# Shared-expert look-ahead ahead of the expert slot loop cut from two chunks to one, with the PE hand-over and the final combine schedule rearranged

A Trainium2 kernel in raw Bass, reviewed for correctness before it was run.

## The reference

~~~python
import numpy as np
import jax
import jax.numpy as jnp
def _softmax(x, axis=-1):
    return jax.nn.softmax(x, axis=axis)
def _gelu(x):
    return jax.nn.gelu(x, approximate=True)
def _silu(x):
    return jax.nn.silu(x)
def _sigmoid(x):
    return jax.nn.sigmoid(x)
def _layernorm(x, axis=-1, eps=1e-05):
    m = jnp.mean(x, axis=axis, keepdims=True)
    v = jnp.var(x, axis=axis, keepdims=True)
    return (x - m) / jnp.sqrt(v + eps)
def _scatter_add(tgt, idx, src, axis=0):
    return tgt.at[idx].add(src)
def _segment_sum(src, seg, n):
    return jax.ops.segment_sum(src, seg, n)
kernel_name = 'mk_decoder_preln_d1_seqx_r8_2707fd'
def setup_inputs(seed: int=0):
    np.random.seed(seed)
    _w = jnp.asarray
    def _rec_inputs():
        import jax
        import jax.numpy as jnp
        _rk = jax.random.key(seed)
        x = -0.0002928 + 1 * jax.random.normal(jax.random.fold_in(_rk, 1), (16, 128, 256), jnp.float32)
        _lenS = 128 - jax.random.randint(jax.random.fold_in(_rk, 7), (16,), 0, max(1, 128 // 4) + 1, jnp.int32)
        _lenS2 = 128 - jax.random.randint(jax.random.fold_in(_rk, 8), (16,), 0, max(1, 128 // 4) + 1, jnp.int32)
        fside_S2_0 = -0.00337071 + 1.01897 * jax.random.normal(jax.random.fold_in(_rk, 11), (128,), jnp.float32)
        _ctx_2048P = jax.random.normal(jax.random.fold_in(_rk, 12), (16, 16, 256), jnp.float32)
        _ctx_2048c = jax.random.dirichlet(jax.random.fold_in(_rk, 512), 0.3 * jnp.ones((16,), jnp.float32), (16, 128))
        _ctx_2048t = jnp.einsum('bsk,bkd->bsd', _ctx_2048c, _ctx_2048P)
        _ctx_2048t = _ctx_2048t * jax.lax.rsqrt(jnp.mean(jnp.square(_ctx_2048t)) + 1e-12) * 0.953939
        ctx_2048 = 0.000675642 + 1.00031 * (_ctx_2048t + 0.3 * jax.random.normal(jax.random.fold_in(_rk, 612), (16, 128, 256), jnp.float32))
        return (x, fside_S2_0, ctx_2048)
    x, fside_S2_0, ctx_2048 = _rec_inputs()
    def _L0_attn_setup():
        import jax, jax.numpy as jnp
        import numpy as np
        import math
        N_HEADS, D_MODEL, D_HEAD = (16, 256, 128)
        BATCH, SEQ = (4, 256)
        ROPE_THETA = 10000.0
        def _rope_cos_sin(seq_len, head_dim, dtype=jnp.float32):
            inv_freq = 1.0 / ROPE_THETA ** (jnp.arange(0, head_dim, 2, dtype=jnp.float32) / head_dim)
            m = jnp.arange(seq_len, dtype=jnp.float32)
            freqs = jnp.outer(m, inv_freq)
            return (jnp.cos(freqs).astype(dtype), jnp.sin(freqs).astype(dtype))
        def _apply_rope(x, cos, sin):
            x1 = x[..., 0::2]
            x2 = x[..., 1::2]
            cos = cos[None, :, None, :]
            sin = sin[None, :, None, :]
            r1 = x1 * cos - x2 * sin
            r2 = x1 * sin + x2 * cos
            out = jnp.stack([r1, r2], axis=-1)
            return out.reshape(x.shape)
        key = jax.random.key(seed)
        ks = jax.random.split(key, 9)
        std = 0.02
        return {'normalized_resid_pre': jax.random.normal(ks[0], (BATCH, SEQ, D_MODEL), jnp.float32), 'W_Q': jax.random.normal(ks[1], (N_HEADS, D_MODEL, D_HEAD), jnp.float32) * std, 'b_Q': jnp.zeros((N_HEADS, D_HEAD), jnp.float32), 'W_K': jax.random.normal(ks[2], (N_HEADS, D_MODEL, D_HEAD), jnp.float32) * std, 'b_K': jnp.zeros((N_HEADS, D_HEAD), jnp.float32), 'W_V': jax.random.normal(ks[3], (N_HEADS, D_MODEL, D_HEAD), jnp.float32) * std, 'b_V': jnp.zeros((N_HEADS, D_HEAD), jnp.float32), 'W_O': jax.random.normal(ks[4], (N_HEADS, D_HEAD, D_MODEL), jnp.float32) * std, 'b_O': jnp.zeros((D_MODEL,), jnp.float32)}
    _L0_attn_all = _L0_attn_setup()
    _L0_attn_in = {k: v for k, v in _L0_attn_all.items() if k in ('W_Q', 'b_Q', 'W_K', 'b_K', 'W_V', 'b_V', 'W_O', 'b_O')}
    del _L0_attn_all
    def _L0_xattn_setup():
        import jax, jax.numpy as jnp
        import numpy as np
        key = jax.random.key(seed)
        ks = jax.random.split(key, 5)
        B, D, L, NH = (2, 128, 256, 8)
        H = D // NH
        return {'v': jax.random.normal(ks[0], (B, D, L), jnp.float32), 'k': jax.random.normal(ks[1], (H, L), jnp.float32) * 0.1, 'bias': jax.random.normal(ks[2], (D,), jnp.float32), 'x1': jax.random.normal(ks[3], (B, D, L), jnp.float32), 'x2': jax.random.normal(ks[4], (B, D, L), jnp.float32), 'num_heads': NH}
    _L0_xattn_all = _L0_xattn_setup()
    _L0_xattn_in = {k: v for k, v in _L0_xattn_all.items() if k in ('k',)}
    del _L0_xattn_all
    def _L0_ffn_setup():
        import jax, jax.numpy as jnp
        import numpy as np
        B, S, H = (4, 128, 256)
        E, K, I, SI = (16, 4, 176, 704)
        def _silu_mul(gu, inter):
            return jax.nn.silu(gu[:, :inter]) * gu[:, inter:]
        key = jax.random.key(seed)
        ks = jax.random.split(key, 7)
        s = 0.02
        return {'hidden_states': jax.random.normal(ks[0], (B, S, H), jnp.float32), 'gate_w': jax.random.normal(ks[1], (E, H), jnp.float32) * s, 'expert_gate_up': jax.random.normal(ks[2], (E, 2 * I, H), jnp.float32) * s, 'expert_down': jax.random.normal(ks[3], (E, H, I), jnp.float32) * s, 'shared_gate_up': jax.random.normal(ks[4], (2 * SI, H), jnp.float32) * s, 'shared_down': jax.random.normal(ks[5], (H, SI), jnp.float32) * s, 'shared_gate_vec': jax.random.normal(ks[6], (1, H), jnp.float32) * s}
    _L0_ffn_all = _L0_ffn_setup()
    _L0_ffn_in = {k: v for k, v in _L0_ffn_all.items() if k in ('gate_w', 'expert_gate_up', 'expert_down', 'shared_gate_up', 'shared_down', 'shared_gate_vec')}
    del _L0_ffn_all
    return {'x': x, 'fside_S2_0': fside_S2_0, 'ctx_2048': ctx_2048, 'L0_attn_W_Q': _L0_attn_in['W_Q'], 'L0_attn_b_Q': _L0_attn_in['b_Q'], 'L0_attn_W_K': _L0_attn_in['W_K'], 'L0_attn_b_K': _L0_attn_in['b_K'], 'L0_attn_W_V': _L0_attn_in['W_V'], 'L0_attn_b_V': _L0_attn_in['b_V'], 'L0_attn_W_O': _L0_attn_in['W_O'], 'L0_attn_b_O': _L0_attn_in['b_O'], 'L0_xattn_k': _L0_xattn_in['k'], 'L0_ffn_gate_w': _L0_ffn_in['gate_w'], 'L0_ffn_expert_gate_up': _L0_ffn_in['expert_gate_up'], 'L0_ffn_expert_down': _L0_ffn_in['expert_down'], 'L0_ffn_shared_gate_up': _L0_ffn_in['shared_gate_up'], 'L0_ffn_shared_down': _L0_ffn_in['shared_down'], 'L0_ffn_shared_gate_vec': _L0_ffn_in['shared_gate_vec']}
def reference(x, fside_S2_0, ctx_2048, L0_attn_W_Q, L0_attn_b_Q, L0_attn_W_K, L0_attn_b_K, L0_attn_W_V, L0_attn_b_V, L0_attn_W_O, L0_attn_b_O, L0_xattn_k, L0_ffn_gate_w, L0_ffn_expert_gate_up, L0_ffn_expert_down, L0_ffn_shared_gate_up, L0_ffn_shared_down, L0_ffn_shared_gate_vec):
    import jax
    import jax.numpy as jnp
    def _L0_attn_ref(normalized_resid_pre, W_Q, b_Q, W_K, b_K, W_V, b_V, W_O, b_O):
        import jax, jax.numpy as jnp
        import numpy as np
        import math
        N_HEADS, D_MODEL, D_HEAD = (16, 256, 128)
        BATCH, SEQ = (4, 256)
        ROPE_THETA = 10000.0
        def _rope_cos_sin(seq_len, head_dim, dtype=jnp.float32):
            inv_freq = 1.0 / ROPE_THETA ** (jnp.arange(0, head_dim, 2, dtype=jnp.float32) / head_dim)
            m = jnp.arange(seq_len, dtype=jnp.float32)
            freqs = jnp.outer(m, inv_freq)
            return (jnp.cos(freqs).astype(dtype), jnp.sin(freqs).astype(dtype))
        def _apply_rope(x, cos, sin):
            x1 = x[..., 0::2]
            x2 = x[..., 1::2]
            cos = cos[None, :, None, :]
            sin = sin[None, :, None, :]
            r1 = x1 * cos - x2 * sin
            r2 = x1 * sin + x2 * cos
            out = jnp.stack([r1, r2], axis=-1)
            return out.reshape(x.shape)
        x = normalized_resid_pre
        T = x.shape[1]
        d_head = W_Q.shape[-1]
        Q = jnp.einsum('btc,ncd->btnd', x, W_Q) + b_Q
        K = jnp.einsum('btc,ncd->btnd', x, W_K) + b_K
        V = jnp.einsum('btc,ncd->btnd', x, W_V) + b_V
        cos, sin = _rope_cos_sin(T, d_head, x.dtype)
        Q = _apply_rope(Q, cos, sin)
        K = _apply_rope(K, cos, sin)
        scores = jnp.einsum('bqnd,bknd->bnqk', Q, K) / math.sqrt(d_head)
        causal = jnp.tril(jnp.ones((T, T), dtype=bool))
        scores = jnp.where(causal[None, None], scores, -jnp.inf)
        probs = jax.nn.softmax(scores, axis=-1)
        z = jnp.einsum('bnqk,bknd->bqnd', probs, V)
        out = jnp.einsum('bqnd,ndm->bqm', z, W_O) + b_O
        return out
    def _L0_xattn_ref(v, k, bias, x1, x2, num_heads):
        import jax, jax.numpy as jnp
        import numpy as np
        B, D, L = v.shape
        H = D // num_heads
        fft_size = 2 * L
        vr = v.reshape(B, H, num_heads, L)
        x1r = x1.reshape(B, H, num_heads, L)
        x2r = x2.reshape(B, H, num_heads, L)
        kv = vr[:, :, :, None, :] * x2r[:, :, None, :, :]
        k_f = jnp.fft.rfft(k.astype(jnp.float32), n=fft_size)
        y = jnp.fft.irfft(jnp.fft.rfft(kv, n=fft_size) * k_f[None, :, None, None, :], n=fft_size)[..., :L]
        skip = bias.astype(jnp.float32).reshape(H, num_heads)[None, :, :, None, None]
        y = y + kv * skip
        out = jnp.einsum('bhijl,bhil->bhjl', y, x1r)
        return out.reshape(B, D, L)
    def _L0_ffn_ref(hidden_states, gate_w, expert_gate_up, expert_down, shared_gate_up, shared_down, shared_gate_vec):
        import jax, jax.numpy as jnp
        import numpy as np
        B, S, H = (4, 128, 256)
        E, K, I, SI = (16, 4, 176, 704)
        def _silu_mul(gu, inter):
            return jax.nn.silu(gu[:, :inter]) * gu[:, inter:]
        orig_shape = hidden_states.shape
        x = hidden_states.reshape(-1, H)
        router_logits = x @ gate_w.T
        routing_probs = jax.nn.softmax(router_logits.astype(jnp.float32), axis=-1)
        topk_w, topk_idx = jax.lax.top_k(routing_probs, K)
        topk_w = topk_w / topk_w.sum(axis=-1, keepdims=True)
        topk_w = topk_w.astype(x.dtype)
        combine = (jax.nn.one_hot(topk_idx, E, dtype=x.dtype) * topk_w[..., None]).sum(1)
        shared = _silu_mul(x @ shared_gate_up.T, SI) @ shared_down.T
        shared = shared * jax.nn.sigmoid(x @ shared_gate_vec.T)
        def step(acc, ew):
            w_gu, w_d, cw = ew
            h = _silu_mul(x @ w_gu.T, I)
            return (acc + h @ w_d.T * cw[:, None], None)
        acc0 = jnp.zeros_like(x)
        sparse, _ = jax.lax.scan(step, acc0, (expert_gate_up, expert_down, combine.T))
        return (shared + sparse).reshape(orig_shape)
    x = x + _L0_attn_ref(_layernorm(x, axis=-1), L0_attn_W_Q, L0_attn_b_Q, L0_attn_W_K, L0_attn_b_K, L0_attn_W_V, L0_attn_b_V, L0_attn_W_O, L0_attn_b_O)
    x = x + _L0_xattn_ref(_layernorm(x, axis=-1), L0_xattn_k, fside_S2_0, ctx_2048, ctx_2048, 8)
    x = x + _L0_ffn_ref(_layernorm(x, axis=-1), L0_ffn_gate_w, L0_ffn_expert_gate_up, L0_ffn_expert_down, L0_ffn_shared_gate_up, L0_ffn_shared_down, L0_ffn_shared_gate_vec)
    return x
_drawn_inputs = setup_inputs
def setup_inputs(seed=0):
    import zlib
    import numpy as np
    out = dict(_drawn_inputs(seed))
    spreads = {'L0_attn_b_Q': (0.0, 0.8),
     'L0_attn_b_K': (0.0, 0.8),
     'L0_attn_b_V': (0.0, 0.1),
     'L0_attn_b_O': (0.0, 0.1)}
    factors = {'L0_attn_W_Q': 8.0,
     'L0_attn_W_K': 8.0,
     'L0_ffn_gate_w': 8.0,
     'L0_ffn_expert_gate_up': 8.0,
     'L0_ffn_expert_down': 8.0,
     'L0_ffn_shared_gate_up': 8.0,
     'L0_ffn_shared_down': 8.0,
     'L0_ffn_shared_gate_vec': 8.0}
    for name, (base, spread) in spreads.items():
        noise = np.random.default_rng([zlib.crc32(name.encode()), seed]).standard_normal(out[name].shape)
        drawn = base * np.exp(spread * noise) if base else spread * noise
        out[name] = jnp.asarray(drawn.astype(out[name].dtype))
    for name, factor in factors.items():
        out[name] = (out[name] * factor).astype(out[name].dtype)
    return out
~~~

## The kernel before

This version passed the check below.

Parts that the change does not touch are left out, as marked.

~~~python
import numpy as np
import concourse.bass as bass
from concourse import mybir
from contextlib import ExitStack
F32 = mybir.dt.float32
F32R = mybir.dt.float32r
ALU = mybir.AluOpType
ACT = mybir.ActivationFunctionType
AX = mybir.AxisListType
BATCH, SEQ, D = 16, 128, 256
HEADS, DH = 16, 128
PAIRS = HEADS // 2
GB = 4
GROUPS = BATCH // GB
GT = GB * SEQ
CH = D // 128
PW = 6 * 128
QE, QO, KE, KO, VV = 0, 128, 256, 384, 512
EPS = 1e-5
SCALE = float(DH) ** -0.5
MASKED = -1e30
WRING = 3
W_AT = [p % WRING for p in range(PAIRS)]
W_USES = [W_AT.count(i) for i in range(WRING)]
W_NTH = [W_AT[:p].count(W_AT[p]) for p in range(PAIRS)]
W_BEFORE = [max(q for q in range(p + PAIRS) if W_AT[q % PAIRS] == W_AT[p]) for p in range(PAIRS)]
RANKS = 8
FILTERS = SEQ // RANKS
EXPERTS, TOPK, INTER, SHARED = 16, 4, 176, 704
IREST = INTER - 128
SBLK = 2 * SHARED // 128
SCH = (SHARED + 127) // 128
SLAST = SHARED - 128 * (SCH - 1)
LG = EXPERTS + 2
TOKENS = BATCH * SEQ
SLOTS = (TOKENS * TOPK + EXPERTS * 127) // 128
EROWS = TOKENS + 128
ROWS = EXPERTS * EROWS + 128
PARTS = 4
XW = D + 2 * TOPK + 1
TOKEN_AT = D + 2 * TOPK
FAR = 100000.0
YBUFS = 3
AHEAD = 2
SUMS = 3
LAST_SUMS = [(SLOTS + i) % SUMS for i in range(SUMS)]
CROSS_AT = 130980
POOL_KV = 12
SUM_ORDER = (3, 0, 1, 2)
TURNS = ((0, True), (1, True), (0, False), (2, True), (3, True), (1, False))
TURN_AT = (2, 2, 0, 1, 0, 1)
TURN_OF = {True: (0, 1, 3, 4), False: (2, 5)}
SHARED_OF = (0, 2, 1, 3)
SHARED_AT = (0, 1, 1, 0)
def gus_part(q):
    return slice(q * SBLK * 128 // PARTS, (q + 1) * SBLK * 128 // PARTS)
def gus_parts(i):
    return -(-min(2 * i + 2, SBLK) * PARTS // SBLK)
EARLY = EXPERTS // 2
PARTS_DOWN = EXPERTS // GB
def by_dma(t):
    return PAIRS <= t < PAIRS * GROUPS - 2
def dma_before(t):
    return min(max(t - PAIRS, 0), PAIRS * (GROUPS - 1) - 2)
def pe_before(t):
    return t - dma_before(t)
def wo_pair(q):
    return (q - 2) % PAIRS
def shared_bank(k, i):
    return (i + (SLOTS if k == GROUPS - 1 and i >= AHEAD else 0)) % 2
def comb_at(nth, j):
    return GROUPS * nth + SUM_ORDER.index(j) + 1
U16 = mybir.dt.uint16
U32 = mybir.dt.uint32
I32 = mybir.dt.int32
BF16 = mybir.dt.bfloat16
def decoder(nc, x_in, wqkv_in, bqk_in, bv_in, wo_in, bo_in, trig_in, mask_in, ident_in,
            ctx_in, ctxt_in, skip_in, toep_in, same_in, gate_in, gue_in, gus_in, down_in, down2_in, downs_in,
            count_in, route_in, out):
    rows_dram = nc.dram_tensor("xs", (ROWS, XW), F32, kind="Internal").ap()
    sums_dram = [nc.dram_tensor(f"sums{i}", (TOKENS + 128, D), F32, kind="Internal").ap() for i in range(SUMS)]
    w_dram = nc.dram_tensor("w_dram", (PAIRS, 2, 128, CH, PW), F32, kind="Internal").ap()
    wo_dram = nc.dram_tensor("wo_dram", (PAIRS, 2, 128, 2, D), F32, kind="Internal").ap()
    prob_dram = nc.dram_tensor("prob_dram", (2, 2, GB * SEQ * 2, SEQ), U16, kind="Internal").ap()
    with ExitStack() as ctx:
        def sb(name, shape, dt=F32, c=ctx):
            return c.enter_context(nc.sbuf_tensor(name, shape, dt))
        def bank(name):
            return ctx.enter_context(nc.psum_tensor(name, [128, 512], F32))
        def sem(name):
            return ctx.enter_context(nc.semaphore(name))
        banks = [bank(f"bank{i}") for i in range(8)]
        x = sb("x", [128, BATCH, D])
        ident = sb("ident", [128, 128])
        stats = sb("stats", [128, BATCH, 6])
        mv = sb("mv", [128, BATCH, 2])
        rstd = sb("rstd", [128, BATCH])
        var = sb("var", [128, BATCH])
        newton = sb("newton", [128, BATCH])
        warm = sb("warm", [128, 1])
        gate = sb("gate", [128, CH, LG])
        gate_both = sb("gate_both", [128, CH, 2 * LG], F32R)
        gate_hi, gate_lo = gate_both[:, :, 0:LG], gate_both[:, :, LG:2 * LG]
        count = sb("count", [128, 2, 128], BF16)
        route = sb("route", [128, 3 * EXPERTS + 2 + BATCH + 1])
        iota = route[:, 0:EXPERTS]
        ebase = route[:, EXPERTS:2 * EXPERTS]
        tiles128 = route[:, 2 * EXPERTS:3 * EXPERTS]
        slot_n = route[:, 3 * EXPERTS:3 * EXPERTS + 1]
        slot_row = route[:, 3 * EXPERTS + 1:3 * EXPERTS + 2]
        at = 3 * EXPERTS + 2
        token_id = route[:, at:at + BATCH]
        spare_id = route[:, at + BATCH:at + BATCH + 1]
        diag = sb("diag", [128, 128], BF16)
        slot_e = sb("slot_e", [128, 128])
        match = sb("match", [128, 2, TOPK])
        found = sb("found", [128, SLOTS])
        token_at = sb("token_at", [128, SLOTS], U32)
        logit = sb("logit", [128, BATCH, LG])
        top = sb("top", [128, BATCH, 8])
        topi = sb("topi", [128, GB, 8], U32)
        topf = sb("topf", [128, GB, 8])
        hit = [sb(f"hit{i}", [128, GB, TOPK, EXPERTS], BF16) for i in range(2)]
        place = sb("place", [128, GB, TOPK, EXPERTS])
        chosen = sb("chosen", [128, GB, EXPERTS], BF16)
        run = sb("run", [128, BATCH + 1, EXPERTS], BF16)
        pos = sb("pos", [128, GB, EXPERTS])
        destf = sb("destf", [128, GB, TOPK])
        dest = sb("dest", [128, BATCH * TOPK], U32)
        expw = sb("expw", [128, BATCH, TOPK + 1])
        wsum = sb("wsum", [128, BATCH])
        weight = sb("weight", [128, BATCH, TOPK])
        share = sb("share", [128, BATCH])
        cnt = sb("cnt", [128, EXPERTS])
        ntile = sb("ntile", [128, EXPERTS])
        ends = sb("ends", [128, EXPERTS])
        before = sb("before", [128, EXPERTS])
        skipped = sb("skipped", [128, EXPERTS])
        slot = sb("slot", [128, 2])
        table = sb("table", [2, 128], I32)
        tails = sb("tails", [128, EXPERTS], I32)
        tctx = ExitStack()
        w_hi = sb("w_hi", [128, WRING, CH, PW], F32R, tctx)
        w_lo = sb("w_lo", [128, WRING, CH, PW], F32R, tctx)
        xt_hi = sb("xt_hi", [128, CH, GT], F32R, tctx)
        xt_lo = sb("xt_lo", [128, CH, GT], F32R, tctx)
        xhat = sb("xhat", [128, GB, D], c=tctx)
        trig = sb("trig", [128, 2, GB, SEQ], c=tctx)
        raw = [sb(f"raw{i}", [128, PW], c=tctx) for i in range(2)]
# ... lines 150 to 230 left out
        gctx = ExitStack()
        ys = [sb(f"ys{j}", [128, SUMS, GB, D], c=gctx) for j in range(GROUPS)]
        gctx.close()
        gue_lo = sb("gue_lo", [128, EXPERTS, CH, 2 * INTER], F32R, ectx)
# ... lines 235 to 352 left out
        xe_loaded = [sem(f"xe_loaded{i}") for i in range(4)]
        y_stored = [sem(f"y_stored{i}") for i in range(SUMS)]
        diag_ready, spread, spread_taken, matched, id_ready = [sem(n) for n in ("diag_ready", "spread", "spread_taken", "matched", "id_ready")]
        ys_loaded = [[sem(f"ys_loaded{i}_{j}") for j in range(GROUPS)] for i in range(SUMS)]
        sums_zero = sem("sums_zero")
        block = ctx.enter_context(nc.Block())
# ... lines 359 to 368 left out
        def _(sp):
# ... lines 370 to 448 left out
            for g in range(1, GROUPS):
                for p in range(PAIRS):
# ... lines 451 to 464 left out
                    if g > 1 and p == 3:
                        sp.wait_ge(y_taken, FILTERS * (g - 1))
                        sp.dma_start(c_t[:], ctxt_in[g - 1]).then_inc(ctxt_loaded, 16)
                    if g == 1 and p >= PAIRS - SUMS:
                        rows = sums_dram[p - PAIRS + SUMS].rearrange("(n p) d -> p n d", p=128)
                        sp.dma_start(rows, zeros[:, 0:D].unsqueeze(1).to_broadcast([128, TOKENS // 128 + 1, D])).then_inc(sums_zero, 16)
                    if p == 5:
# ... lines 472 to 485 left out
            sp.wait_ge(zero_filled, 16)
            sp.wait_ge(sums_zero, 16 * SUMS)
            for part in range(4):
                e = slice(part * EXPERTS // 4, (part + 1) * EXPERTS // 4)
# ... lines 490 to 511 left out
            for i in LAST_SUMS:
                sp.wait_ge(y_stored[i], 16 * len(range(i, SLOTS, SUMS)))
                for j in SUM_ORDER:
                    rows = sums_dram[i][0:TOKENS, :].rearrange("(p n) d -> p n d", n=BATCH)
                    sp.dma_start(ys[j][:, i], rows[:, j * GB:(j + 1) * GB, :]).then_inc(ys_loaded[i][j], 16)
            for j in (0, 3, 1, 2):
                if j < GROUPS - 1:
                    sp.wait_ge(comb_done, comb_at(SUMS - 1, j))
                for b in (GB * j, GB * j + 2):
                    if j == GROUPS - 1:
# ... lines 522 to 524 left out
        SMALL = 5 * 16
        @block.tensor
        def _(pe):
# ... lines 528 to 711 left out
            def shared_gate(k, i):
# ... lines 713 to 719 left out
                if n > 1:
                    pe.wait_ge(sg_done, n - 1)
                    if i == 1:
                        pe.wait_ge(hm_done, n - 1)
                if k == GROUPS - 1 and AHEAD <= i < AHEAD + 2:
                    pe.wait_ge(eh_done, SLOTS - 1 + i - AHEAD)
                shared_block(2 * i, banks[2 + shared_bank(k, i)], q).then_inc(gate_ready, 1)
            def shared_rise(k, i):
# ... lines 728 to 730 left out
                if n == 1:
                    pe.wait_ge(zt_taken, 2 * PAIRS * GROUPS)
                if k == GROUPS - 1 and AHEAD <= i < AHEAD + 2:
                    pe.wait_ge(eht_taken, SLOTS - 1 + i - AHEAD)
                    pe.wait_ge(rest_lo_done, SLOTS - 1 + i - AHEAD)
                elif n > 1:
                    pe.wait_ge(hm_done, n - 1)
                shared_block(2 * i + 1, banks[4 + shared_bank(k, i)], q).then_inc(upb_ready, 1)
            def shared_up(k, i):
                shared_gate(k, i)
                if i < SCH - 1:
# ... lines 742 to 884 left out
            attention(step)
            def shared_down(k, i):
                n = k * SCH + i
                pe.wait_ge(hm_done, n + 1)
# ... lines 889 to 905 left out
                if s >= 2:
                    pe.wait_ge(eh_lo_done, s - 1)
                for c in range(CH):
                    last = nc.tensor.transpose(banks[s % 2][:, c * 128:(c + 1) * 128],
                                               xe[s % 4][:, c * 128:(c + 1) * 128], ident[:])
                last.then_inc(et_ready, 1)
            def slot_up(s, e):
                pe.wait_ge(eh_lo_done, s + 1)
                if s >= 2:
                    pe.wait_ge(eh_done, s - 1)
                product3(banks[2 + s % 2][:, 0:2 * INTER],
                         [(xe_hi[s % 2][:, c, :], xe_lo[s % 2][:, c, :],
                           gue_hi[:, e, c, :].rearrange("p a n -> p (a n)"),
                           gue_lo[:, e, c, :].rearrange("p a n -> p (a n)"))
                          for c in range(CH)]).then_inc(eup_ready, 1)
            def slot_turn(s):
                pe.wait_ge(eh_done, s + 1)
                if s >= 2:
                    pe.wait_ge(eht_taken, s - 1)
                    pe.wait_ge(rest_lo_done, s - 1)
                nc.tensor.transpose(banks[4 + s % 2][:, 0:128], eh[s % 2][:, 0:128], ident[:])
                nc.tensor.transpose(banks[4 + s % 2][:, 128:256], eh[s % 2][:, 128:256],
                                    ident[:]).then_inc(eht_ready, 1)
            def slot_down(s, e):
                pe.wait_ge(eht_taken, s + 1)
                if s >= 2:
                    pe.wait_ge(ey_taken, s - 1)
                else:
                    pe.wait_ge(acc_added, GB * 3)
                o = banks[6 + s % 2][:, 0:D]
                w1 = dne[:, e, :].rearrange("p a n -> p (a n)")
                w2 = dnp[:, e, :].rearrange("p a n -> p (a n)")
                nc.tensor.matmul(o, eht[s % 2][:], w1, start=True, stop=False)
                pe.wait_ge(rest_hi_done, s + 1)
                nc.tensor.matmul(o, rest_hi[s % 2][:], w2, start=False, stop=False)
                pe.wait_ge(rest_lo_done, s + 1)
                nc.tensor.matmul(o, rest_lo[s % 2][:], w2, start=False, stop=True).then_inc(ey_ready, 1)
            def slot_expert(s):
                return bass.ds(pe.value_load(table[0:1, s:s + 1], min_val=0, max_val=EXPERTS - 1), 1)
            def unit(k, i):
                shared_up(k, i)
                n = k * SCH + i - 1
                if n >= 0 and not (k == 2 and i == 0) and not (k == 3 and i == 0):
                    shared_down(n // SCH, n % SCH)
            def conv(lo, hi, skipped=None):
                for f in range(lo, hi):
                    if f == skipped:
                        continue
                    if f > 1:
                        pe.wait_ge(y_taken, FILTERS * (GROUPS - 1) + f - 1)
                    cross_conv(GROUPS - 1, f, banks[f % 2])
            last = GROUPS - 1
            shared_rise(0, 1)
            token_logits(2, banks[0])
            shared_gate(0, 2)
            pe.wait_ge(logit_taken, 3)
            cross_turn_v(last)
            shared_rise(0, 2)
            shared_down(0, 0)
            for j in range(2):
                pe.wait_ge(vt_taken, 2 * last + j + 1)
                cross_skip(last, j, banks[j])
            shared_down(0, 1)
            pe.wait_ge(skip_taken, 2 * GROUPS)
            conv(0, 3)
            unit(0, 3)
            conv(3, 5)
            pe.wait_ge(y_taken, FILTERS * last + 4)
            token_ranks(2, banks[1])
            unit(0, 4)
            pe.wait_ge(rank_taken, 3)
            conv(5, 9)
            unit(0, 5)
            conv(9, 12)
            unit(1, 0)
            conv(12, FILTERS)
            unit(1, 1)
            pe.wait_ge(y_taken, FILTERS * GROUPS)
            cross_back(last)
            unit(1, 2)
            shared_gate(1, 3)
            pe.wait_ge(back_added, 2 * GROUPS)
            token_turn(4)
            shared_rise(1, 3)
            token_logits(last, banks[0])
            shared_down(1, 2)
            shared_up(1, 4)
            token_ranks(last, banks[1])
            shared_down(1, 3)
            unit(1, 5)
            pe.wait_ge(logit_taken, GROUPS)
            pe.wait_ge(cnt_taken, 1)
            token_turn(5)
            shared_down(1, SCH - 1)
            unit(2, 0)
            unit(2, 1)
            unit(2, 2)
            pe.wait_ge(slot_ready, 1)
            nc.tensor.transpose(banks[1][0:2, 256:384], slot[:], ident[:])
            pe.wait_ge(diag_ready, 1)
            nc.tensor.matmul(banks[1][:, 384:512], count[:, 1, :], diag[:], start=True, stop=True,
                             skip_group_check=True).then_inc(spread, 1)
            for i in range(3, SCH):
                unit(2, i)
            shared_up(GROUPS - 1, 0)
            shared_down(2, SCH - 1)
            shared_up(GROUPS - 1, 1)
            pe.wait_ge(table_ready, 1)
            pe.wait_ge(spread_taken, 1)
            slot_transpose(0)
            slot_transpose(1)
            pe.wait_ge(hm_done, 3 * SCH + AHEAD)
            pe.wait_ge(gue_hi_done, EXPERTS)
            pe.wait_ge(gue_lo_done, EXPERTS)
            pe.wait_ge(down_loaded, 3 * 16)
            pe.wait_ge(dnp_hi_done, PARTS_DOWN)
            pe.wait_ge(dnp_lo_done, PARTS_DOWN)
            experts = [slot_expert(0), None, None, None]
            for s in range(SLOTS + 2):
                if s < SLOTS:
                    slot_up(s, experts[s % 4])
                if s + 1 < SLOTS:
                    experts[(s + 1) % 4] = slot_expert(s + 1)
                if s + 2 < SLOTS:
                    slot_transpose(s + 2)
                if s >= 2:
                    slot_down(s - 2, experts[(s - 2) % 4])
                if s == SLOTS:
                    shared_gate(GROUPS - 1, AHEAD)
                if 1 <= s <= SLOTS:
                    slot_turn(s - 1)
                if s == SLOTS:
                    shared_rise(GROUPS - 1, AHEAD)
            for i in range(AHEAD + 1, SCH):
                shared_down(GROUPS - 1, i - AHEAD - 1)
                shared_up(GROUPS - 1, i)
            for i in range(SCH - AHEAD - 1, SCH):
                shared_down(GROUPS - 1, i)
        @block.scalar
        def _(act):
            def split_hi(n):
                act.wait_ge(raw_loaded[n % 2], 16 * (n // 2 + 1))
                p = n // CH
                if p >= WRING and n % CH == 0:
                    act.wait_ge(w_stored[W_AT[p]], 64 * W_NTH[p])
                    act.wait_ge(v_ready, 2 * (p - WRING) + 2)
                nc.scalar.copy(w_hi[:, W_AT[p], n % CH, :], raw[n % 2][:]).then_inc(w_hi_done, 1)
            def out_hi(q):
                if q == 0:
                    act.wait_ge(wo_loaded, 16)
                if q >= WRING:
                    act.wait_ge(w_stored[W_AT[q]], 64 * W_NTH[q])
                if q > WRING + 1:
                    act.wait_ge(wo_done, q - WRING - 1)
                r = wo_pair(q)
                nc.scalar.copy(wo_hi[:, W_AT[q]], wo_raw[:, 2 * r:2 * r + 2, :]).then_inc(wo_hi_done, 1)
            def route_exp(g):
                bs = slice(g * GB, (g + 1) * GB)
                act.wait_ge(shifted, g + 1)
                nc.scalar.activation(expw[:, bs], expw[:, bs], ACT.Exp).then_inc(exp_ready, 1)
            roots = [0]
            def root(lo, hi):
                k = roots[0]
                roots[0] += 1
                act.wait_ge(var_ready, 2 * k + 2)
                nc.scalar.activation(rstd[:, lo:hi], newton[:, lo:hi], ACT.Sqrt).then_inc(rstd_ready, 1)
            def gus_high(q):
                act.wait_ge(gus_loaded[q], 16)
                nc.scalar.copy(gus_hi[:, :, gus_part(q)], gus_raw[:, :, gus_part(q)]).then_inc(gus_hi_done, 1)
            def shared_silu(k, i):
                n = k * SCH + i
                act.wait_ge(gate_ready, n + 1)
                if n > 1:
                    act.wait_ge(hm_done, n - 1)
                if i < SCH - 1:
                    nc.scalar.activation(sg[n % 2][:], banks[2 + shared_bank(k, i)][:], ACT.Silu).then_inc(sg_done, 1)
                else:
                    nc.scalar.activation(sg[n % 2][128 - SLAST:128, :], banks[2 + shared_bank(k, i)][0:SLAST, :],
                                         ACT.Silu).then_inc(sg_done, 1)
            def take_turned(dst, h, ready, taken):
                for c in range(CH):
                    act.wait_ge(ready, 2 * h + c + 1)
                    nc.scalar.copy(dst[:, c * GB:(c + 1) * GB, :],
                                   banks[c][:].rearrange("p (b t) -> p b t", b=GB)).then_inc(taken, 1)
            def tokens_high(n):
                for c in range(CH):
                    act.wait_ge(tt_ready, CH * n + c + 1)
                    if n == 1 and c == 0:
                        act.wait_ge(logit_ready, 1)
                    if n == 4 and c == 0:
                        act.wait_ge(gate_ready, SCH)
                        act.wait_ge(logit_ready, 3)
                    if n == 5 and c == 0:
                        act.wait_ge(gate_ready, 2 * SCH)
                    nc.scalar.copy(th[TURN_AT[n]][:, c, :], banks[c][:]).then_inc(th_done, 1)
            def beside_first(g, p, live):
                if g == 1 and p == 1:
                    act.wait_ge(consts_loaded, 6 * 16)
                    nc.scalar.copy(gate_hi, gate[:]).then_inc(gate_hi_done, 1)
                if g > 1 and live(0) and p == 2:
                    tokens_high(g - 2)
            def prob_planes(t, h):
                act.wait_ge(prob_ready[h], t + 1)
                if dma_before(t):
                    act.wait_ge(prob_stored, 16 * (2 * dma_before(t) + h - 1))
                nc.scalar.copy(planes[h][:], prob[h][:].bitcast(U16).rearrange("p b (k i) -> p b i k", i=2)).then_inc(planes_ready, 1)
            def weigh_probs(t, h):
                act.wait_ge(rtotal_ready, 2 * t + h + 1)
                for b in range(GB):
                    last = nc.scalar.activation(prob[h][:, b, :], prob[h][:, b, :], ACT.Copy,
                                                scale=rtotal[:, h, b:b + 1])
                last.then_inc(prob_ready[h], 1)
            root(0, GB)
            split_hi(0)
            split_hi(1)
            def step(g, p, live, first):
                s = g * PAIRS + p
# ... lines 1123 to 1256 left out
            act.wait_ge(dnp_lo_done, PARTS_DOWN)
            for i in range(AHEAD):
                shared_silu(GROUPS - 1, i)
            def slot_high(s):
# ... lines 1261 to 1264 left out
            def slot_silu(s):
                act.wait_ge(eup_ready, s + 1)
                if s < 2:
                    act.wait_ge(hm_done, 3 * SCH + AHEAD)
                else:
                    act.wait_ge(eh_done, s - 1)
# ... lines 1271 to 1279 left out
            for s in range(SLOTS + 1):
# ... lines 1281 to 1284 left out
                if s >= 1:
                    slot_turned_take(s - 1)
            for i in range(AHEAD, SCH):
                shared_silu(GROUPS - 1, i)
        @block.gpsimd
        def _(pool):
# ... lines 1291 to 1374 left out
            scatter(last, 0, GB * TOPK)
            pool.wait_ge(sums_zero, 16 * SUMS)
            for s in range(SLOTS):
                pool.wait_ge(id_ready, s + 1)
                pool.wait_ge(ey_taken, s + 1)
                if s >= SUMS:
                    pool.wait_ge(y_stored[s % SUMS], 16 * (s // SUMS))
                nc.gpsimd.indirect_dma_start(
                    sums_dram[s % SUMS], bass.IndirectOffsetOnAxis(ap=token_at[:, s:s + 1], axis=0), ysb[s % YBUFS][:], None,
                    compute_op=ALU.add).then_inc(y_stored[s % SUMS], 16)
        @block.vector
        def _(dve):
# ... lines 1387 to 1814 left out
            dve.wait_ge(back_added, 2 * GROUPS)
            token_moments(last * GB, BATCH)
            tokens_normal(last)
            shared_mult(1, 2)
            tokens_low(4)
            tokens_again(1)
            shared_mult(1, 3)
            logits_take(last, banks[0])
            route_choose(last)
            route_flags(last)
            route_shift(last)
            route_weights(last)
            route_place(last, banks[1])
            route_dest(last)
            counts_take()
            shared_mult(1, 4)
            shared_mult(1, 5)
            for e in range(2):
                expert_low(e)
            tokens_low(5)
            shared_add(1)
            for e in range(2, 4):
                expert_low(e)
            def rest_low(part):
                e = slice(part * GB, (part + 1) * GB)
                dve.wait_ge(dnp_hi_done, part + 1)
                nc.vector.tensor_tensor(dnp[0:64, e], dnp[0:64, e].bitcast(F32), again[0:64], ALU.subtract).then_inc(dnp_lo_done, 1)
            e = 4
            for i in range(SCH):
                shared_mult(2, i)
                if i == 0:
                    slot_table()
                if i == 2:
                    slot_table_take()
                for _ in range(2):
                    if e < EXPERTS:
                        expert_low(e)
                        e += 1
                if i < PARTS_DOWN:
                    rest_low(i)
            def slot_low(s):
                dve.wait_ge(eh_hi_done, s + 1)
                if s >= 2:
                    dve.wait_ge(eup_ready, s - 1)
                nc.vector.tensor_tensor(xe_lo[s % 2][:], banks[s % 2][:, 0:D].rearrange("p (c t) -> p c t", c=CH),
                                        xe_hi[s % 2][:].bitcast(F32), ALU.subtract).then_inc(eh_lo_done, 1)
            def slot_mult(s):
                dve.wait_ge(es_done, s + 1)
                if s >= 2:
                    dve.wait_ge(eht_ready, s - 1)
                h, up = sg[(s + 1) % 2][:, 0:INTER], banks[2 + s % 2][:, INTER:2 * INTER]
                nc.vector.tensor_tensor(eh[s % 2][:, 0:INTER], up, h, ALU.mult)
                nc.vector.tensor_tensor(eh[s % 2][:, 192:192 + IREST], up[:, 128:INTER], h[:, 128:INTER], ALU.mult).then_inc(eh_done, 1)
            def slot_out(s):
                dve.wait_ge(ey_ready, s + 1)
                if s >= YBUFS:
                    dve.wait_ge(y_stored[(s - YBUFS) % SUMS], 16 * ((s - YBUFS) // SUMS + 1))
                dve.wait_ge(id_ready, s + 1)
                nc.vector.tensor_scalar(ysb[s % YBUFS][:], banks[6 + s % 2][:, 0:D], found[:, s:s + 1], None,
                                        ALU.mult).then_inc(ey_taken, 1)
            def slot_rest(s):
                dve.wait_ge(eht_taken, s + 1)
                if s >= 2:
                    dve.wait_ge(ey_ready, s - 1)
                nc.vector.tensor_tensor(rest_lo[s % 2][64:128, :], banks[4 + s % 2][64:128, 128:256],
                                        rest_hi[s % 2][64:128, :].bitcast(F32), ALU.subtract).then_inc(rest_lo_done, 1)
            def slot_ids(s):
                dve.wait_ge(xe_loaded[s % 4], 16 * (s // 4 + 1))
                nc.vector.scalar_tensor_tensor(match[:, s % 2], xe[s % 4][:, D:D + TOPK], slot_e[:, s:s + 1],
                                               xe[s % 4][:, D + TOPK:TOKEN_AT], ALU.is_equal, ALU.mult).then_inc(matched, 1)
                nc.vector.tensor_scalar(token_at[:, s:s + 1], xe[s % 4][:, TOKEN_AT:TOKEN_AT + 1], FAR, spare_id,
                                        ALU.add, ALU.min)
                dve.wait_ge(matched, s + 1)
                nc.vector.tensor_reduce(found[:, s:s + 1], match[:, s % 2], AX.X, ALU.add).then_inc(id_ready, 1)
            for i in range(AHEAD):
                shared_mult(GROUPS - 1, i)
            dve.wait_ge(spread_taken, 1)
            slot_low(0)
            slot_ids(0)
            slot_low(1)
            slot_ids(1)
            for i in range(2):
                nc.vector.memset(eh[i][:, INTER:192], 0.0)
                nc.vector.memset(eh[i][:, 192 + IREST:256], 0.0)
                nc.vector.memset(rest_lo[i][0:64, :].bitcast(F32), 0.0)
            shared_add(2)
            for s in range(SLOTS + 2):
                if s < SLOTS:
                    slot_mult(s)
                if s + 2 < SLOTS:
                    slot_low(s + 2)
                    slot_ids(s + 2)
                if s >= 2:
                    slot_out(s - 2)
                if 1 <= s <= SLOTS:
                    slot_rest(s - 1)
            def combine(nth, j):
                xj = x[:, GB * j:GB * (j + 1), :]
                dve.wait_ge(ys_loaded[LAST_SUMS[nth]][j], 16)
                if nth:
                    dve.wait_ge(comb_done, comb_at(nth - 1, j))
                nc.vector.tensor_tensor(xj, xj, ys[j][:, LAST_SUMS[nth]], ALU.add).then_inc(comb_done, 1)
            dve.wait_ge(acc_added, GB * (GROUPS - 1))
            for i in range(AHEAD, SCH):
                shared_mult(GROUPS - 1, i)
                for nth, j in {2: ((0, 3), (0, 0)), 3: ((0, 1), (0, 2), (1, 3)), 4: ((1, 0), (1, 1)),
                               5: ((1, 2), (2, 3), (2, 0))}[i]:
                    combine(nth, j)
            dve.wait_ge(comb_done, comb_at(SUMS - 1, GROUPS - 1))
            shared_add(GROUPS - 1)
            combine(SUMS - 1, 1)
            combine(SUMS - 1, 2)
_INS = ["x", "wqkv", "bqk", "bv", "wo", "bo", "trig", "mask", "ident", "ctx", "ctxt", "skip", "toep", "same", "gate",
        "gue", "gus", "down", "down2", "downs", "count", "route"]
def layouts(x, fside_S2_0, ctx_2048, L0_attn_W_Q, L0_attn_b_Q, L0_attn_W_K, L0_attn_b_K, L0_attn_W_V, L0_attn_b_V,
            L0_attn_W_O, L0_attn_b_O, L0_xattn_k, L0_ffn_gate_w, L0_ffn_expert_gate_up, L0_ffn_expert_down,
            L0_ffn_shared_gate_up, L0_ffn_shared_down, L0_ffn_shared_gate_vec):
    a = np.asarray
    def qk(w):
        return a(w).reshape(PAIRS, 2, CH, 128, 64, 2).transpose(0, 2, 3, 5, 1, 4).reshape(PAIRS, CH, 128, 256)
    wv = a(L0_attn_W_V).reshape(PAIRS, 2, CH, 128, DH).transpose(0, 2, 3, 1, 4).reshape(PAIRS, CH, 128, 256)
    wqkv = np.concatenate([qk(L0_attn_W_Q), qk(L0_attn_W_K), wv], axis=3)
    def bias(b):
        return a(b).reshape(PAIRS, 2, 64, 2).transpose(1, 2, 0, 3).reshape(128, PAIRS, 2)
    freqs = np.outer(np.arange(SEQ, dtype=np.float32),
                     (1.0 / np.float32(10000.0) ** (np.arange(0, DH, 2, dtype=np.float32) / DH)).astype(np.float32))
    gate = np.zeros((LG, D), np.float32)
    gate[:EXPERTS], gate[EXPERTS] = a(L0_ffn_gate_w), a(L0_ffn_shared_gate_vec)[0]
    sgu, full = a(L0_ffn_shared_gate_up), 128 * (SCH - 1)
    pairs = np.stack([sgu[:full].reshape(SCH - 1, 128, D), sgu[SHARED:SHARED + full].reshape(SCH - 1, 128, D)], 1)
    gus = np.concatenate([pairs.reshape(2 * full, D), sgu[full:SHARED], sgu[SHARED + full:]])
    dwn = a(L0_ffn_expert_down).transpose(2, 0, 1)
    down2 = np.zeros((128, EXPERTS, D), np.float32)
    down2[:IREST], down2[64:64 + IREST] = dwn[128:], dwn[128:]
    sdn = a(L0_ffn_shared_down).T
    downs = np.zeros((128, SCH, D), np.float32)
    downs[:, :SCH - 1] = sdn[:full].reshape(SCH - 1, 128, D).transpose(1, 0, 2)
    downs[:SLAST, SCH - 1] = downs[128 - SLAST:, SCH - 1] = sdn[full:]
    e, n = np.arange(EXPERTS), np.arange(128)[:, None]
    ids = BATCH * n + np.arange(BATCH) - int(FAR)
    spare = TOKENS + n
    route = np.concatenate([np.tile(np.concatenate([e, EROWS * e, 128 * e]), (128, 1)), n, 128 * n, ids, spare], 1)
    kpad = np.pad(a(L0_xattn_k), ((0, 0), (SEQ, 0)))
    count = np.stack([np.triu(np.ones((128, 128)), 1), np.ones((128, 128))], 1)
    return {
        "x": a(x).transpose(1, 0, 2),
        "wqkv": wqkv,
        "bqk": np.concatenate([bias(L0_attn_b_Q), bias(L0_attn_b_K)], axis=2),
        "bv": a(L0_attn_b_V).T,
        "wo": a(L0_attn_W_O).transpose(1, 0, 2),
        "bo": a(L0_attn_b_O),
        "trig": np.tile(np.stack([np.cos(freqs).T, np.sin(freqs).T], 1)[:, :, None, :], (2, 1, GB, 1)).astype(np.float32),
        "mask": np.where(np.tril(np.ones((SEQ, SEQ), bool)), 0.0, MASKED).astype(np.float32),
        "ident": np.eye(128, dtype=np.float32),
        "ctx": a(ctx_2048).transpose(1, 0, 2),
        "ctxt": a(ctx_2048).reshape(GROUPS, GB, SEQ, CH, 128).transpose(0, 4, 3, 1, 2).reshape(GROUPS, 128, CH * GB, SEQ),
        "skip": a(fside_S2_0).reshape(SEQ, 1),
        "toep": np.stack([kpad[:, SEQ - p:SEQ - p + D] for p in range(SEQ)]),
        "same": np.kron(np.eye(FILTERS), np.ones((RANKS, RANKS))).astype(np.float32),
        "gate": gate.reshape(LG, CH, 128).transpose(2, 1, 0),
        "gue": a(L0_ffn_expert_gate_up).reshape(EXPERTS, 2 * INTER, CH, 128).transpose(3, 0, 2, 1),
        "gus": gus.reshape(SBLK * 128, CH, 128).transpose(2, 1, 0),
        "down": dwn[:128],
        "down2": down2,
        "downs": downs,
        "count": count.astype(mybir.dt.np(BF16)),
        "route": route.astype(np.float32),
    }
def kernel(**inputs):
    import concourse.bacc as bacc
    from concourse.bass_utils import run_bass_kernel_spmd
    laid_out = layouts(**inputs)
    nc = bacc.Bacc("TRN2", target_bir_lowering=False, num_devices=1)
    arrays, args = {}, []
    for name in _INS:
        array = np.ascontiguousarray(laid_out[name])
        arrays[f"in_{name}"] = array
        args.append(nc.dram_tensor(f"in_{name}", array.shape, mybir.dt.from_np(array.dtype), kind="ExternalInput").ap())
    out = nc.dram_tensor("out", (SEQ, BATCH, D), F32, kind="ExternalOutput").ap()
    decoder(nc, *args, out)
    done = run_bass_kernel_spmd(nc, [arrays], core_ids=[0])
    return done.results[0]["out"].transpose(1, 0, 2)
~~~

## The change

The last token group's shared FFN is run partly before the 79 routed expert slots and partly after them. The change keeps only chunk 0 in front, so the slot pipeline can start earlier: the first two slot transposes now precede the last shared down-projection of `k = 2`. Chunk 1 joins the chunks that fill the tail, and eleven of the twelve combine steps are spread over chunks 1 to 5 so that loading the partial sums overlaps more shared work.

~~~diff
--- before.py
+++ after.py
@@ -40,9 +40,9 @@
 XW = D + 2 * TOPK + 1
 TOKEN_AT = D + 2 * TOPK
 FAR = 100000.0
 YBUFS = 3
-AHEAD = 2
+AHEAD = 1
 SUMS = 3
 LAST_SUMS = [(SLOTS + i) % SUMS for i in range(SUMS)]
 CROSS_AT = 130980
 POOL_KV = 12
@@ -1007,14 +1007,13 @@
                              skip_group_check=True).then_inc(spread, 1)
             for i in range(3, SCH):
                 unit(2, i)
             shared_up(GROUPS - 1, 0)
-            shared_down(2, SCH - 1)
-            shared_up(GROUPS - 1, 1)
             pe.wait_ge(table_ready, 1)
             pe.wait_ge(spread_taken, 1)
             slot_transpose(0)
             slot_transpose(1)
+            shared_down(2, SCH - 1)
             pe.wait_ge(hm_done, 3 * SCH + AHEAD)
             pe.wait_ge(gue_hi_done, EXPERTS)
             pe.wait_ge(gue_lo_done, EXPERTS)
             pe.wait_ge(down_loaded, 3 * 16)
@@ -1916,14 +1915,13 @@
                 nc.vector.tensor_tensor(xj, xj, ys[j][:, LAST_SUMS[nth]], ALU.add).then_inc(comb_done, 1)
             dve.wait_ge(acc_added, GB * (GROUPS - 1))
             for i in range(AHEAD, SCH):
                 shared_mult(GROUPS - 1, i)
-                for nth, j in {2: ((0, 3), (0, 0)), 3: ((0, 1), (0, 2), (1, 3)), 4: ((1, 0), (1, 1)),
-                               5: ((1, 2), (2, 3), (2, 0))}[i]:
+                for nth, j in {1: ((0, 3),), 2: ((0, 0), (0, 1)), 3: ((0, 2), (1, 3), (1, 0)),
+                               4: ((1, 1), (1, 2), (2, 3)), 5: ((2, 0), (2, 1))}.get(i, ()):
                     combine(nth, j)
             dve.wait_ge(comb_done, comb_at(SUMS - 1, GROUPS - 1))
             shared_add(GROUPS - 1)
-            combine(SUMS - 1, 1)
             combine(SUMS - 1, 2)
 _INS = ["x", "wqkv", "bqk", "bv", "wo", "bo", "trig", "mask", "ident", "ctx", "ctxt", "skip", "toep", "same", "gate",
         "gue", "gus", "down", "down2", "downs", "count", "route"]
 def layouts(x, fside_S2_0, ctx_2048, L0_attn_W_Q, L0_attn_b_Q, L0_attn_W_K, L0_attn_b_K, L0_attn_W_V, L0_attn_b_V,
~~~

## The check

The check is the build for the chip, then a run in the instruction-level simulator with its race detector on. The run must end, and the outputs must be finite and agree with the reference within bounds. The ways it can end:

A. it passes
B. a data race: two accesses to the same memory (SBUF, PSUM or DRAM) that nothing orders, a PSUM bank conflict among them
C. a semaphore race: a wait that different increments can meet, or an increment or clear that is not ordered with a wait and can change what the wait sees
D. deadlock or hang: instructions wait on each other for ever, whether the build finds the cycle, the simulator stops, or the run times out
E. NaN or inf turns up in an output or on the way
F. wrong values: finite, but they differ from the reference by more than the check allows
G. a read of memory that was never written or still holds another tile's data, or an access out of bounds
H. the build refuses the kernel: no space, an operand or instruction that the hardware rules do not allow, or a check of the builder such as low-precision accumulation
I. the chip stops the program with an error

## The review, before the run

Constants: `SLOTS = (8192 + 2032)//128 = 79`, `SCH = 6`, `GROUPS = 4`. `AHEAD` drops from 2 to 1, and `shared_bank` is not edited.

**Bank parity at the hand-over (least trusted).** Slot s uses bank `2 + s % 2` for gate/up and bank `4 + s % 2` for the turned activations. The last slot, 78, therefore owns banks 2 and 4. The first shared chunk after the slots should take the other parity, since its waits name slot 77: `SLOTS - 1 + i - AHEAD` is 78 for `i == AHEAD`.
- Old: `shared_bank(3, 2) = (2 + 79) % 2 = 1`, giving banks 3 and 5. Those are slot 77's banks, so a count of 78 was right.
- New: `shared_bank(3, 1) = (1 + 79) % 2 = 0`, giving banks 2 and 4. Those are slot 78's banks, while the waits still ask only for slot 77. The formula adds `SLOTS` without subtracting `AHEAD`, so it held only for an even `AHEAD`.

**PE trip s = 79:** `slot_down(77)`, `shared_gate(3, 1)`, `slot_turn(78)`, `shared_rise(3, 1)`.

**Bank 2, `shared_gate(3, 1)`.** Its own wait `eh_done >= 78` does not cover slot 78. However, `slot_down(77)` has already waited for `rest_lo_done >= 78`. DVE issues `slot_rest(77)` on its trip 78, after `slot_mult(78)`, which itself waited for `es_done >= 79`. In-order completion on DVE therefore covers both readers of bank 2. The same chain covers `sg[1]`, shared by slot 78 and n = 19. This is safe by accident.

**Bank 4, `shared_rise(3, 1)`.**
- `slot_turn(78)` transposes into `banks[4 + 78 % 2]`, which is bank 4, and signals `eht_ready`.
- ACT's `slot_turned_take(78)` then has to copy it out. DVE's `slot_rest(78)` reads `banks[4][64:128, 128:256]`.
- The next PE work is `shared_block(3, banks[4 + 0], q)`, a full-width chunk over the same bank.
- Its waits are `eht_taken >= 78` and `rest_lo_done >= 78`. `slot_down(77)` has already met both.
- Slot 78's reads would need 79 on each. The first wait for 79 is in `slot_down(78)`, on trip 80, after the overwrite. The `elif` with `hm_done` is skipped.

So nothing orders PE's write of bank 4 against the ACT and DVE reads of slot 78. The Trainium skill's page "PSUM — Partial Sum Buffer" says two engines on one bank and quadrant at once collide, and that the hardware does not arbitrate. The addresses also overlap here. Even if slot 78 holds only padding and the numbers survive, the race detector sees the pair.

**Second tail chunk.** i = 2 goes to banks 3 and 5 and waits for 79, which is more than it needs. Later chunks alternate under `sg_done` and `hm_done`. Safe.

**Start of the slots.** Chunk (3, 0) uses banks 2 and 4. PE and ACT both wait for `hm_done >= 3 * SCH + AHEAD = 19` before slot 0 or 1 reuses them. Safe.

**Moved `shared_down(2, SCH - 1)`.** DVE runs `slot_low` and `slot_ids` for slots 0 and 1 before `shared_add(2)`. PE issues both transposes before that down-projection. `table_ready` and `spread_taken` still precede the transposes. No wait cycle is visible.

**Chunk counts.** PE runs gate/up (3, 0), then (3, 1) at `s == SLOTS`, then 2 to 5. Downs are 0 to 3 in the first tail loop, then 4 and 5. ACT and DVE split as `range(1)` and `range(1, 6)`. Counts agree.

**Combine schedule.** The order is (0; 3,0,1,2), (1; 3,0,1,2), (2; 3,0,1,2), with (2, 2) after `shared_add`. It matches `SUM_ORDER` and `comb_at`, twelve increments in all. The output waits `comb_at(2, j)` remain correct.

**Other letters.** Semaphores keep their producers, and no new shape, dtype or allocation appears. Wrong values in slot 78 are possible, but the unordered access comes first.

Chances: A 4%, B 87%, C 1%, D 3%, E 1%, F 3%, G 0.5%, H 0.3%, I 0.2%.

Forecast: B

## The result

The version failed with a data race.

~~~text
PsumBankConflict: PSUM bank conflict (core 0): Activation READ(bank4) and the earlier PE WRITE(bank4) both use PSUM bank 4, partitions 0-31, and nothing orders them: the earlier instruction is PE instruction #4898 and engine Activation is only synchronized with PE instructions through #4892. Two engines may not access one 2048-byte PSUM bank within the same 32-partition quadrant at the same time, reads included and whether or not their bytes overlap (here partitions 0-127 on PE and 0-127 on Activation): the bank is one single-ported RAM per partition and the hardware does not arbitrate. On trn2 the NEFF runs to completion and NRT reports TRAINIUM_NC_ERROR_TYPE_PSUM_COLLISION (NRT_EXEC_COMPLETED_WITH_ERR, code 1004), a colliding read can return corrupted data and a colliding Activation or DVE write is mostly dropped; measured for every pairing of a PE write, an Activation read or write and a DVE read or write in one block, clean across quadrants and across banks. Order the two with a semaphore wait, or put them on different banks. (neuron-cc's scheduler fences such pairs, in a pass concourse does not run; Tile serializes the accesses to each PSUM bank.)
Prior Instruction I-11487 :  PE Matmult out=[dt.float32@bank4_set:[[512, 128], [1, 512]]] in=[dt.float32r@th0_set+512:[[1024, 128], [1, 512]], dt.float32r@gus_lo_set+1792:[[2816, 128], [1, 128]]] start_tensor_calc=False stop_tensor_calc=True tile_size=(128, 128) tile_position=(0, 0)  update:S[upb_ready]++1
Current Instruction I-13874 : ACT TensorCopy wait:S[ey_ready]>=77 out=[dt.float32r@rest_hi0_set:[[128, 128], [1, 128]]] in=[dt.float32@bank4_set+128:[[512, 128], [1, 128]]]  update:S[rest_hi_done]++1
~~~

## The repair

A later version passed the same check. Against the failing version:

~~~diff
--- before.py
+++ after.py
@@ -61,19 +61,19 @@
 def by_dma(t):
     return PAIRS <= t < PAIRS * GROUPS - 2
 def dma_before(t):
     return min(max(t - PAIRS, 0), PAIRS * (GROUPS - 1) - 2)
 def pe_before(t):
     return t - dma_before(t)
 def wo_pair(q):
     return (q - 2) % PAIRS
 def shared_bank(k, i):
-    return (i + (SLOTS if k == GROUPS - 1 and i >= AHEAD else 0)) % 2
+    return (i + (SLOTS + AHEAD if k == GROUPS - 1 and i >= AHEAD else 0)) % 2
 def comb_at(nth, j):
     return GROUPS * nth + SUM_ORDER.index(j) + 1
 U16 = mybir.dt.uint16
 U32 = mybir.dt.uint32
 I32 = mybir.dt.int32
 BF16 = mybir.dt.bfloat16
 def decoder(nc, x_in, wqkv_in, bqk_in, bv_in, wo_in, bo_in, trig_in, mask_in, ident_in,
             ctx_in, ctxt_in, skip_in, toep_in, same_in, gate_in, gue_in, gus_in, down_in, down2_in, downs_in,
             count_in, route_in, out):
~~~

## Why

**The fault.** It is in `shared_bank`, which the change did not edit:

`return (i + (SLOTS if k == GROUPS - 1 and i >= AHEAD else 0)) % 2`

With `SLOTS = 79`, the last slot is 78. It owns banks 2 and 4 through `banks[2 + s % 2]` and `banks[4 + s % 2]`. The first shared chunk after the slots, `i == AHEAD`, waits, among the slots, only for slot 77, since `SLOTS - 1 + i - AHEAD` is 78. Those waits therefore suit banks 3 and 5.
- With `AHEAD = 2` the formula gives (2 + 79) % 2 = 1: banks 3 and 5, as the waits need.
- With `AHEAD = 1` it gives (1 + 79) % 2 = 0: banks 2 and 4, the banks of slot 78.

**Order of events.** On PE trip s = 79 the calls are `slot_down(77)`, `shared_gate(3, 1)`, `slot_turn(78)` and `shared_rise(3, 1)`. `slot_turn(78)` transposes into bank 4. `shared_rise(3, 1)` then writes the same bank. Its waits `eht_taken >= 78` and `rest_lo_done >= 78` were already met inside `slot_down(77)`. Nothing makes PE wait, before that write, for ACT and DVE to read slot 78's data in bank 4; the first wait for 79 on either of these semaphores is in `slot_down(78)`, on trip 80.

**The message.** The PE instruction updates `upb_ready` and reads `gus_lo_set+1792`. A row is 2816 long, so one chunk is 1408, and 1792 = 1408 + 3 · 128. That is weight block 3, or `2 * i + 1` with i = 1. Among the groups, only k = 3 puts i = 1 on bank 4, so this is `shared_rise(3, 1)`.

The ACT copy reads columns 128 to 255 of bank 4 into `rest_hi0`, so it belongs to an even slot. It waits for `ey_ready >= 77`. DVE guards the matching `rest_lo` buffer with `ey_ready, s - 1`; by the same rule the copy belongs to s = 78. The text of that ACT function is left out above. ACT knows PE only through #4892, while the write is #4898.

**The repair.** One line changes: the added term becomes `SLOTS + AHEAD`. Chunk 1 now gets (1 + 79 + 1) % 2 = 1, banks 3 and 5, and chunk 2 gets banks 2 and 4. The existing waits then name the right slots: 78 covers slot 77 for chunk 1, and 79 covers slot 78 for chunk 2. At `i == AHEAD` the sum is `2 * AHEAD + SLOTS`, whose parity is that of `SLOTS` for any `AHEAD`.

This is a cure. The write moves to a bank whose readers PE has already waited for, namely `eht_taken`, `rest_hi_done` and `rest_lo_done` at 78, all in `slot_down(77)`. No check is relaxed and no wait is added.

The moved `shared_down(2, SCH - 1)`, the two earlier slot transposes and the new combine schedule have nothing to do with the fault. The repair leaves them as they are, and that version passes.

**Not settled.** The tool's message shows one finding. It does not say whether DVE's `slot_rest(78)` read of bank 4 would also be reported, though no wait covers it either. Whether the outputs would have been wrong is also not shown: no run tells whether slot 78 holds real tokens or only padding for these inputs.

## On a chip

Yes, it could do harm. By the Trainium skill's page "PSUM — Partial Sum Buffer", a PE write and a ScalarE read overlapping in one bank and quadrant raise `PSUM_COLLISION`, with status 1004, and the read mostly returns wrong data. By the code, even without overlap in time, a PE write that lands first replaces slot 78's turned activations; whether either happens in a given run depends on timing, and no chip run is shown.

## The review in hindsight

The review was right, and the deciding step was to evaluate `shared_bank(3, 1)` with real numbers and set the result beside the unchanged wait: "New: `shared_bank(3, 1) = (1 + 79) % 2 = 0`, giving banks 2 and 4. Those are slot 78's banks, while the waits still ask only for slot 77." It then followed PE trip s = 79 and separated the two banks. It closed bank 2 through the DVE chain behind `rest_lo_done`, and left bank 4 open because the first wait for 79 on `eht_taken` or `rest_lo_done` comes one trip later.

The tool's message names the same bank, and its operands lead to the same PE call and to an ACT read of slot 78. The repair is also the review's diagnosis, that the formula "adds `SLOTS` without subtracting `AHEAD`": adding or subtracting makes no difference modulo 2. The review kept wrong values apart as a possible consequence, which the run does not decide.

## What to carry to other kernels

When a tuning constant changes, evaluate every expression that selects a buffer or bank by parity from it, including functions outside the diff; a formula may have held only because the old value was even. At a hand-over between two loops that share banks, write down the bank of the last producer, the bank of the next writer and the count each wait asks for, and check that the wait names the trip whose data is in that bank. Check each bank separately, since one may be covered by a longer chain of waits while its neighbour is not.
